# A change to a kernel

A Trainium2 kernel in raw Bass. Each change is traced through the code before it is run; then its result is given, and at the end why.

## The inputs

From the reference program:

~~~python
kernel_name = 'mk_decoder_postln_d4_seqx_r8_5ed7bc'
~~~

The reference program's inputs, by name, type and shape:

~~~text
x: float32 [16, 256, 128]
ctx_1024: float32 [16, 64, 128]
mask_BxS2_bk0: bool [16, 64]
mask_BxS_bk0: bool [16, 256]
mask_Bx1x1xS2_ff0: float32 [16, 1, 1, 64]
L0_attn_W_f: float32 [128, 128]
L0_attn_b_f: float32 [128]
L0_attn_W_i: float32 [128, 128]
L0_attn_b_i: float32 [128]
L0_attn_W_h: float32 [128, 128]
L0_attn_b_h: float32 [128]
L0_xattn_Wq: float32 [128, 128]
L0_xattn_Wkv: float32 [256, 128]
L0_xattn_Wout: float32 [128, 128]
L0_xattn_bout: float32 [128]
L0_ffn_clip_x: float32 [1]
L0_ffn_clip_down: float32 [1]
L0_ffn_w_gate: float32 [352, 128]
L0_ffn_w_up: float32 [352, 128]
L0_ffn_w_down: float32 [128, 352]
L1_attn_Wq: float32 [128, 128]
L1_attn_bq: float32 [128]
L1_attn_Wk: float32 [128, 128]
L1_attn_bk: float32 [128]
L1_attn_Wv: float32 [128, 128]
L1_attn_bv: float32 [128]
L1_attn_Wo: float32 [128, 128]
L1_attn_bo: float32 [128]
L1_xattn_Wq: float32 [128, 1024]
L1_xattn_Wkv: float32 [128, 2048]
L1_xattn_Wout: float32 [1024, 128]
L1_xattn_bout: float32 [128]
L1_ffn_gate_w: float32 [8, 128]
L1_ffn_ln_w: float32 [128]
L1_ffn_ln_b: float32 [128]
L1_ffn_fc1s: float32 [8, 512, 128]
L1_ffn_b1s: float32 [8, 512]
L1_ffn_fc2s: float32 [8, 128, 512]
L1_ffn_b2s: float32 [8, 128]
L2_attn_in_proj: float32 [128, 64]
L2_attn_out_proj: float32 [64, 128]
L2_attn_frequencies: float32 [64]
L2_attn_decays: float32 [64]
L2_attn_ss_W: float32 [128, 128]
L2_attn_ss_b: float32 [128]
L2_attn_gate_W: float32 [128, 128]
L2_attn_gate_b: float32 [128]
L2_attn_fin_W: float32 [128, 128]
L2_attn_fin_b: float32 [128]
L2_xattn_Wq: float32 [128, 128]
L2_xattn_bq: float32 [128]
L2_xattn_Wk: float32 [128, 128]
L2_xattn_bk: float32 [128]
L2_xattn_Wv: float32 [128, 128]
L2_xattn_bv: float32 [128]
L2_xattn_Wo: float32 [128, 128]
L2_xattn_bo: float32 [128]
L2_ffn_rhs: float32 [128, 128]
L3_attn_Wq: float32 [128, 128]
L3_attn_bq: float32 [128]
L3_attn_Wk: float32 [128, 128]
L3_attn_bk: float32 [128]
L3_attn_Wv: float32 [128, 256]
L3_attn_bv: float32 [256]
L3_attn_Wg: float32 [128, 256]
L3_attn_bg: float32 [256]
L3_attn_Wo: float32 [256, 128]
L3_attn_bo: float32 [128]
L3_xattn_cq_w: float32 [128, 128]
L3_xattn_cq_b: float32 [128]
L3_xattn_ck_w: float32 [128, 128]
L3_xattn_ck_b: float32 [128]
L3_xattn_cv_w: float32 [128, 128]
L3_xattn_cv_b: float32 [128]
L3_xattn_co_w: float32 [128, 128]
L3_xattn_co_b: float32 [128]
L3_xattn_co_g: float32 [128]
L3_xattn_co_be: float32 [128]
L3_xattn_sq_w: float32 [128, 128]
L3_xattn_sq_b: float32 [128]
L3_xattn_sk_w: float32 [128, 128]
L3_xattn_sk_b: float32 [128]
L3_xattn_sv_w: float32 [128, 128]
L3_xattn_sv_b: float32 [128]
L3_xattn_so_w: float32 [128, 128]
L3_xattn_so_b: float32 [128]
L3_xattn_so_g: float32 [128]
L3_xattn_so_be: float32 [128]
L3_xattn_fi_w: float32 [128, 512]
L3_xattn_fi_b: float32 [512]
L3_xattn_fo_w: float32 [512, 128]
L3_xattn_fo_b: float32 [128]
L3_xattn_fo_g: float32 [128]
L3_xattn_fo_be: float32 [128]
L3_ffn_w1_w: float32 [512, 128]
L3_ffn_w1_s: float32 [512]
L3_ffn_w2_w: float32 [512, 128]
L3_ffn_w2_s: float32 [512]
L3_ffn_h1_w: float32 [512, 512]
L3_ffn_h1_s: float32 [512]
L3_ffn_h2_w: float32 [512, 512]
L3_ffn_h2_s: float32 [512]
L3_ffn_w3_w: float32 [128, 512]
L3_ffn_w3_s: float32 [128]
~~~

## The kernel

This version passes the check below. Parts that the changes do not touch are left out, as marked.

~~~python
from contextlib import ExitStack
import numpy as np
import concourse.bass as bass
from concourse import mybir
ALU = mybir.AluOpType
ACT = mybir.ActivationFunctionType
AX = mybir.AxisListType.X
F32 = mybir.dt.float32
BF16 = mybir.dt.bfloat16
U32 = mybir.dt.uint32
I32 = mybir.dt.int32
U8 = mybir.dt.uint8
P = 128
B, S, D = 16, 256, 128
KV = 64
H, DK = 16, 8
TOK = B * S
G = 2
T = G * S
NT = T // P
ITERS = B // G
# ... lines 22 to 26 left out
class Signals:
    def __init__(self, ctx, nc, name, **steps):
        self.name, self.sem, self.place, self.total, self.next = name, {}, {}, {}, {}
        for engine, names in steps.items():
            names = names.split()
            self.sem[engine] = ctx.enter_context(nc.semaphore(f"{name}_{engine}"))
            self.total[engine], self.next[engine] = len(names), 0
            for i, step in enumerate(names):
                self.place[engine, step] = i
    def up(self, engine, step):
        assert self.place[engine, step] == self.next[engine], (self.name, engine, step)
        self.next[engine] = (self.next[engine] + 1) % self.total[engine]
        return self.sem[engine], 1
    def done(self, engine, step, n):
        return self.sem[engine], n * self.total[engine] + self.place[engine, step] + 1
# ... lines 42 to 72 left out
MAGIC = 1.5 * 2.0 ** 23
QMAX = 127.0
INNER = 352
CH = 3
QG = 2 * CH + 1
TINY = 1e-30
class WeightQuant:
    def __init__(self, ctx, nc, mem, natural, scales):
        self.mem, self.natural, self.scales = mem, natural, scales
        self.sig = Signals(ctx, nc, "weights", dve="max min max_d min_d amax scale inv norm norm_d magic whole",
                           pe="first second", act="copy0 copy1 copy2")
    def dve(self, dve):
        m, sg, nat, sc = self.mem, self.sig, self.natural, self.scales
# ... lines 86 to 94 left out
        dve.tensor_scalar(sc[:, 0, :], sc[:, 1, :], TINY, 1.0 / QMAX, ALU.max, ALU.mult).then_inc(*sg.up("dve", "scale"))
# ... lines 96 to 102 left out
        dve.tensor_scalar(nat, nat, MAGIC, None, ALU.add).then_inc(*sg.up("dve", "magic"))
        dve.wait_ge(*sg.done("dve", "magic", 0))
        dve.tensor_scalar(nat, nat, -MAGIC, None, ALU.add).then_inc(*sg.up("dve", "whole"))
    def pe(self, pe):
        m, sg = self.mem, self.sig
        pe.wait_ge(*sg.done("dve", "whole", 0))
        for c in range(QG + CH):
            bank = (m.S[0], m.S[1])[c // 8]
            mm = pe.transpose(bank[:, (c % 8) // 4, (c % 4) * P:(c % 4 + 1) * P],
                              self.natural[:, c * P:(c + 1) * P], m.ident)
            if c == 7:
                mm.then_inc(*sg.up("pe", "first"))
        mm.then_inc(*sg.up("pe", "second"))
    def act(self, act):
        m, sg = self.mem, self.sig
        act.wait_ge(*sg.done("pe", "first", 0))
        for half in range(2):
            act.activation(m.whole[:, 4 * half:4 * half + 4, :].rearrange("p c k -> p (c k)"),
                           m.S[0][:, half, :], ACT.Copy).then_inc(*sg.up("act", f"copy{half}"))
        act.wait_ge(*sg.done("pe", "second", 0))
        act.activation(m.whole[:, 8:10, :].rearrange("p c k -> p (c k)"), m.S[1][:, 0, 0:2 * P], ACT.Copy)\
           .then_inc(*sg.up("act", "copy2"))
class GlobalScale:
    def __init__(self, ctx, nc, name, buf, clip):
        self.buf, self.clip = buf, clip
        self.sig = Signals(ctx, nc, name, dve="max min amax product scale inv", pool="all", act="sigmoid")
    def act(self, act):
        act.activation(self.buf[:, 3:4], self.clip, ACT.Sigmoid).then_inc(*self.sig.up("act", "sigmoid"))
# ... lines 131 to 135 left out
    def dve(self, dve, source, negated=False):
        b, sg = self.buf, self.sig
        first, second = source if negated else (source, source)
        dve.tensor_reduce(b[:, 0:1], first, AX, ALU.max).then_inc(*sg.up("dve", "max"))
# ... lines 140 to 145 left out
        dve.tensor_tensor(b[:, 4:5], b[:, 2:3], b[:, 3:4], ALU.mult).then_inc(*sg.up("dve", "product"))
        dve.wait_ge(*sg.done("dve", "product", 0))
        dve.tensor_scalar(b[:, 4:5], b[:, 4:5], 1.0 / QMAX, None, ALU.mult).then_inc(*sg.up("dve", "scale"))
# ... lines 149 to 151 left out
def quantise(dve, sig, n, source, work, whole, inv):
    dve.tensor_scalar(work, source, inv, QMAX, ALU.mult, ALU.min).then_inc(*sig.up("dve", "q1"))
    dve.wait_ge(*sig.done("dve", "q1", n))
    dve.tensor_scalar(work, work, -QMAX - 1.0, MAGIC, ALU.max, ALU.add).then_inc(*sig.up("dve", "q2"))
    dve.wait_ge(*sig.done("dve", "q2", n))
    dve.tensor_scalar(whole, work, -MAGIC, None, ALU.add).then_inc(*sig.up("dve", "q3"))
# ... lines 158 to 168 stand in the diff
                          self.xscale.buf[:, 4:5].broadcast_to([P, 2 * CH]), ALU.mult)\
           .then_inc(*self.setup.up("dve", "scales"))
        dve.memset(m.hmax[:, :], 0.0).then_inc(*self.setup.up("dve", "run"))
# ... lines 172 to 213 stand in the diff
        self.setup = Signals(ctx, nc, "down_setup", dve="scale")
    def dve_setup(self, dve):
        dve.tensor_tensor(self.mem.downscale[:, :], self.wscales[:, 0, QG:QG + 1], self.hscale.buf[:, 4:5], ALU.mult)\
           .then_inc(*self.setup.up("dve", "scale"))
        dve.wait_ge(*self.setup.done("dve", "scale", 0))
SEG, DIL = 64, 4
SEGS = S // SEG
NEAR = SEG // DIL
PAIRS = 8
EXPERTS = 8
# ... lines 224 to 227 left out
FC = FF // P
class Choice:
    CHUNKS = 4
    def __init__(self, ctx, nc, mem, probs, tri, bits, iota, token, block):
        self.mem, self.probs, self.tri, self.bits = mem, probs, tri, bits
        self.iota, self.token, self.block = iota, token, block
        self.setup = Signals(ctx, nc, "choice_setup", dve="ones tri ones_f expert0 expert1 level turned_block same probs all_levels",
# ... lines 235 to 246 left out
    def dve(self, dve):
# ... lines 248 to 251 left out
        bank = m.Z[:, 0:n]
# ... lines 253 to 265 left out
        for it in range(BITS):
# ... lines 267 to 283 left out
        before, total, scan, out = (x.rearrange("p (t e) -> p t e", e=EXPERTS) for x in work)
# ... lines 285 to 323 left out
        dve.tensor_scalar(hi, hi, MAGIC, None, ALU.add).then_inc(*rk.up("dve", "hi1"))
        dve.wait_ge(*rk.done("dve", "hi1", 0))
        dve.tensor_scalar(hi, hi, -MAGIC, None, ALU.add).then_inc(*rk.up("dve", "hi"))
# ... lines 327 to 353 left out
        dve.tensor_copy(m.slots, m.PT[:, 1, 0:32]).then_inc(*rk.up("dve", "slots"))
# ... lines 355 to 365 left out
        for it in range(BITS):
# ... lines 367 to 394 left out
class Experts:
# ... lines 396 to 398 left out
        self.mem, self.w1, self.b1, self.w2, self.b2, self.gain, self.shift = mem, w1, b1, w2, b2, gain, shift
        self.rows, self.total = rows, total
# ... lines 401 to 406 left out
    def hidden(self, e, c):
        return self.mem.wide_q[:, FC * (e % 2) + c, :]
    def pool(self, pool, slots_ready, rows_ready):
# ... lines 410 to 417 left out
        def root(e):
            pool.wait_ge(*tk.done("dve", f"aggr{NT - 1}", e))
            pool.tensor_tensor(m.rstd[:, :], m.moments[:, :, 1], m.eps4[:, :], ALU.add).then_inc(*tk.up("pool", "eps"))
            pool.wait_ge(*tk.done("pool", "eps", e))
            pool.tensor_tensor(m.rstd[:, :], m.rstd[:, :], m.minus_half[:, :], ALU.pow).then_inc(*tk.up("pool", "rstd"))
# ... lines 423 to 442 left out
    def pe(self, pe):
# ... lines 444 to 451 left out
        def hidden(e):
            pe.wait_ge(*tk.done("act", "out", e))
            for c in range(FC):
                if e >= 1:
                    pe.wait_ge(*hd.done("act", f"g{c}", e - 1))
                pe.matmul(m.S[c // 2][:, c % 2, :], self.w1[:, e * FF + c * P:e * FF + (c + 1) * P], m.chosen[e % 2],
                          start=True, stop=True).then_inc(*hd.up("pe", f"h{c}"))
# ... lines 459 to 477 left out
    def act(self, act):
# ... lines 479 to 485 left out
        def gelu(e):
            if e >= 2:
                act.wait_ge(*rs.done("pe", "o", e - 2))
            for c in range(FC):
                act.wait_ge(*hd.done("pe", f"h{c}", e))
                act.activation(self.hidden(e, c), m.S[c // 2][:, c % 2, :], ACT.Gelu_apprx_tanh,
                               bias=self.b1[:, e * FC + c:e * FC + c + 1]).then_inc(*hd.up("act", f"g{c}"))
# ... lines 493 to 536 left out
PAD = P + S
class LongKernel:
    def __init__(self, ctx, nc, mem, w, stored):
        self.mem, self.w, self.stored = mem, w, stored
        self.sig = Signals(ctx, nc, "long_kernel", pe="k", act="decay rate env sin",
                           dve="freq arg turns turns2 r1 r2 r3 abs quarter modes prod zero k")
    def act(self, act):
        w, m, sg = self.w, self.mem, self.sig
        act.activation(m.modes[:, 0:1], w["decays"], ACT.Exp).then_inc(*sg.up("act", "decay"))
        act.wait_ge(*sg.done("act", "decay", 0))
        act.activation(m.modes[:, 1:2], m.modes[:, 0:1], ACT.Copy, scale=-1.0).then_inc(*sg.up("act", "rate"))
        act.wait_ge(*sg.done("act", "rate", 0))
        act.activation(m.mode_env[:, :], w["steps"], ACT.Exp, scale=m.modes[:, 1:2]).then_inc(*sg.up("act", "env"))
        act.wait_ge(*sg.done("dve", "quarter", 0))
        act.activation(m.mode_arg[:, :], m.mode_arg[:, :], ACT.Sin).then_inc(*sg.up("act", "sin"))
    def dve(self, dve):
        w, m, sg = self.w, self.mem, self.sig
# ... lines 554 to 559 left out
        dve.tensor_scalar(turns, arg, 1.0 / TWO_PI, MAGIC, ALU.mult, ALU.add).then_inc(*sg.up("dve", "turns"))
        dve.wait_ge(*sg.done("dve", "turns", 0))
        dve.tensor_scalar(turns, turns, -MAGIC, None, ALU.add).then_inc(*sg.up("dve", "turns2"))
# ... lines 563 to 577 left out
    def pe(self, pe):
        m, sg = self.mem, self.sig
        pe.wait_ge(*sg.done("dve", "prod", 0))
        pe.matmul(m.Z[:, 0:S], m.mode_prod[:, :], m.mode_arg[:, :], start=True, stop=True).then_inc(*sg.up("pe", "k"))
    def sync(self, sp, dst):
        sp.wait_ge(*self.sig.done("dve", "k", 0))
        sp.dma_start(dst.rearrange("(h l) -> h l", l=PAD), self.mem.kernel_pad[:, :]).then_inc(self.stored, 16)
HALF = 64
# ... lines 586 to 588 left out
class Convolution:
    def __init__(self, ctx, nc, mem, kernel, result):
        self.mem, self.kernel, self.result = mem, kernel, result
        self.loaded = [ctx.enter_context(nc.semaphore(f"toeplitz{i}")) for i in range(BUFFERS)]
        self.stored = [ctx.enter_context(nc.semaphore(f"conv_stored{i}")) for i in range(2)]
        self.sig = Signals(ctx, nc, "conv", pe=each(LOADS, "c"), act=each(LOADS, "out"), dve=each(LOADS, "out"))
    def load(self, sp, n):
        for hb in range(2):
            first = (HALF * hb + 8 * n) * PAD + P - HALF + 1
            rows = bass.AP(self.kernel.tensor, first, [[1, HALF], [PAD, 8], [1, S]])
            sp.dma_start(self.mem.toeplitz[n % BUFFERS][HALF * hb:HALF * hb + HALF, :, :], rows).then_inc(self.loaded[n % BUFFERS], 16)
    def store(self, sp, n):
        sp.wait_ge(*self.sig.done("act", f"out{n}", 0))
        sp.wait_ge(*self.sig.done("dve", f"out{n}", 0))
        for hb in range(2):
            rows = bass.AP(self.result.tensor, (HALF * hb + 8 * n) * ROW, [[S, P], [4 * ROW, 2], [1, S]])
            sp.dma_start(rows, self.mem.conv_rows[n % 2][:, hb, :].rearrange("p (i t) -> p i t", i=2)).then_inc(self.stored[n % 2], 16)
    def fetch(self, sp, at, dst, loaded):
        rows = bass.AP(self.result.tensor, at * T, [[ROW, P], [1, T]])
# ... lines 608 to 626 left out
    def act(self, act, n):
        m, i = self.mem, n % 4
        act.wait_ge(*self.sig.done("pe", f"c{n}", 0))
        if n >= 2:
            act.wait_ge(self.stored[n % 2], 32 * (n // 2))
        act.activation(m.conv_rows[n % 2][:, 0, :], m.banks[0][:, i, :], ACT.Copy).then_inc(*self.sig.up("act", f"out{n}"))
    def dve(self, dve, n):
        m, i = self.mem, n % 4
        dve.wait_ge(*self.sig.done("pe", f"c{n}", 0))
        if n >= 2:
            dve.wait_ge(self.stored[n % 2], 32 * (n // 2))
        dve.tensor_copy(m.conv_rows[n % 2][:, 1, :], m.banks[1][:, i, :]).then_inc(*self.sig.up("dve", f"out{n}"))
# ... lines 639 to 641 left out
def weave(ahead, behind, ticks, lag=LAG):
    for _ in range(lag):
        next(ahead)
    done, counts = object(), [lag, 0]
    live = [(1, behind), (0, ahead)]
    while live:
        for pair in list(live):
# ... lines 649 to 660 left out
    for rest in (near, far):
# ... lines 662 to 675 left out
    def up(self, engine, step):
        clock = self.clock
        assert self.place[engine, step] == clock.next[engine], (engine, step)
        clock.next[engine] = (clock.next[engine] + 1) % clock.total[engine]
        return clock.sem[engine], 1
    def done(self, engine, step, it):
        return self.clock.sem[engine], it * self.clock.total[engine] + self.place[engine, step] + 1
# ... lines 683 to 693 left out
class LaneNorm:
# ... lines 695 to 697 left out
        self.sig = Section(clock, dve=tile_steps("stats", "aggr", "scaled"), pool="eps rstd", **steps)
        self.halves = [("first_", slice(0, T // 2), range(0, NT // 2)), ("", slice(T // 2, T), range(NT // 2, NT))]
    def tokens(self, i):
        return self.lane.heads[:, i, :] if self.in_heads else self.lane.bank[:, 3, i * P:(i + 1) * P]
    def dve(self, dve, n, z_ready):
        m, sg = self.lane, self.sig
        dve.wait_ge(*z_ready)
        for i in range(NT):
            dve.bn_stats(m.stats[:, i, :], self.tokens(i)).then_inc(*sg.up("dve", f"stats{i}"))
# ... lines 707 to 717 left out
        m, sg = self.lane, self.sig
# ... lines 719 to 723 left out
    def pe(self, pe, n, meanwhile=None):
        m, sg = self.lane, self.sig
        yield
        if meanwhile is not None:
            meanwhile()
        m.keep_busy(pe, m.bank[:, 1, :], m.name + " norm")
        for (half, _, tiles), bank in zip(self.halves, (0, 1)):
            pe.wait_ge(*sg.done("dve", f"scaled{tiles[-1]}", n))
            for k, i in enumerate(tiles):
                mm = pe.transpose(m.bank[:, bank, k * P:(k + 1) * P], m.xs[:, i, :], m.ident)
            mm.then_inc(*sg.up("pe", half + "features"))
        yield
    def act(self, act, n, gain=None, shift=None, out=None):
        m, sg = self.lane, self.sig
        out = m.xf[:, :] if out is None else out
        yield
        for (half, cols, _), bank in zip(self.halves, (0, 1)):
# ... lines 741 to 753 left out
        self.sig = Section(clock, pe="z")
        self.loaded = clock.loaded
    def sync(self, sp, source, at):
        rows = bass.AP(source.tensor, at * T * D, [[D, P], [P * D, NT], [1, D]])
        sp.dma_start(self.lane.heads[:, :, :], rows).then_inc(self.loaded, 16)
    def pe(self, pe, n, x):
        m, sg = self.lane, self.sig
        pe.wait_ge(self.loaded, 16 * n + 16)
        for i in range(NT):
            out = m.bank[:, 3, i * P:(i + 1) * P]
            pe.matmul(out, x[:, i * P:(i + 1) * P], m.ident, start=True, stop=False)
            mm = pe.matmul(out, m.ident, m.heads[:, i, :], start=False, stop=True)
        mm.then_inc(*sg.up("pe", "z"))
        yield
# ... lines 768 to 772 left out
        self.sig = Section(clock, pe="turned", act="stored")
    def pe(self, pe, n, xs_ready):
        m = self.lane
        pe.wait_ge(*xs_ready)
        for q in range(2):
            for hb in range(2):
                rows = slice(HALF * hb, HALF * hb + HALF)
                mm = pe.matmul(m.bank[rows, 2, q * NT * HALF:(q + 1) * NT * HALF], self.reverse[:, HALF - HALF * q:P - HALF * q],
                               m.xs[:, :, rows], start=True, stop=True)
        mm.then_inc(*self.sig.up("pe", "turned"))
        yield
    def act(self, act, n, tokens):
        act.wait_ge(*self.sig.done("pe", "turned", n))
        act.activation(tokens.rearrange("p (e q d) -> p q e d", q=2, d=HALF),
                       self.lane.bank[:, 2, :].rearrange("p (q e d) -> p q e d", q=2, d=HALF), ACT.Copy).then_inc(*self.sig.up("act", "stored"))
        yield
# ... lines 789 to 791 left out
        self.sig = Section(clock, pool="x", dve="q1 q2 q3 resid", pe="product z")
# ... lines 793 to 795 left out
    def dve(self, dve, n, h):
        m, sg = self.lane, self.sig
        quantise(dve, sg, n, h, m.quant_work, m.whole_h[:, :, :], self.hscale.buf[:, 5:6])
        yield
        dve.wait_ge(*sg.done("pool", "x", n))
        dve.wait_ge(*sg.done("pe", "product", n))
        dve.scalar_tensor_tensor(out=m.sum, in0=m.bank[:, 0, :], scalar=m.downscale, in1=m.sum,
                                 op0=ALU.mult, op1=ALU.add).then_inc(*sg.up("dve", "resid"))
        yield from idle(2)
    def pe(self, pe, n):
        m, sg = self.lane, self.sig
# ... lines 807 to 827 left out
        self.sig = Section(clock, pe="q k v vd " + each(G, "scores", "peaks", "turned", "out", "back") + " "
                                     + each(G, "dil_scores", "dil_peaks", "dil_turned", "dil_out", "dil_sum") + " z",
                           act="q v0 v1 biased " + each(G, "exp", "copied") + " " + each(G, "dil_exp", "end", "middle"),
                           dve="keys0 keys1 keys2 keys3 dil0 dil1 dil2 dil3 vd0 vd1 "
                               + each(G, "max0_", "max1_", "query0_", "query1_", "recip", "norm") + " "
                               + each(G, "dil_max0_", "dil_max1_", "dil_query0_", "dil_query1_", "dil_recip", "dil_weight",
# ... lines 834 to 846 left out
        m, sg, w = self.lane, self.sig, self.w
        bank = m.bank
# ... lines 849 to 963 left out
        m, sg = self.lane, self.sig
        bank = m.bank
# ... lines 966 to 1001 left out
        m, sg = self.lane, self.sig
        bank = m.bank
# ... lines 1004 to 1070 left out
        self.lane, self.w, self.bias = lane, w, bias
# ... lines 1072 to 1074 left out
        self.sig = Section(clock, pool="ctx qmask kmask",
                           pe="q0 q1 q2 q3 q4 q5 q6 q7 k0 k1 v0 v1 w0 w1 scores0 scores1 "
                              + " ".join(f"first{u} second{u} out{u}" + (f" scores{u + 2}" if u + 2 < NT else "") for u in range(NT)),
                           act="biased q0 q2 q4 q6 v0 v1 w00 w01 exp0 "
                               + " ".join(f"copy0_{u} copy1_{u}" + (f" exp{u + 1}" if u + 1 < NT else "") for u in range(NT)),
                           dve="q1 q3 q5 q7 k00 k01 k10 k11 w10 w11 " + order)
    TICKS = 5 + 2 * NT + 1
    def pool(self, pool, n, words, mask_words, mask_ready):
        m, sg = self.lane, self.sig
# ... lines 1084 to 1090 left out
        m, sg, w = self.lane, self.sig, self.w
        bank, beside = m.bank, m.beside
# ... lines 1093 to 1103 left out
        for kind, at, first in (("k", 0, 0), ("v", PAIRS * P, 2)):
# ... lines 1105 to 1173 left out
        m, sg = self.lane, self.sig
        bank = m.bank
# ... lines 1176 to 1207 left out
        m, sg = self.lane, self.sig
        bank = m.bank
# ... lines 1210 to 1255 left out
class LaneGate:
    def __init__(self, clock, lane, w):
        self.lane, self.w = lane, w
        self.sig = Section(clock, pe="logits", dve="max sub sum recip prob", act="exp", pool="gates save")
    def view(self, x):
        return x.rearrange("p (t e) -> p t e", e=EXPERTS)
    def pe(self, pe, n, x_ready):
        m = self.lane
        m.keep_busy(pe, m.bank[:, 2, :], "gate")
        m.beside["free"] = False
        pe.wait_ge(*x_ready)
        for i in range(NT):
            mm = pe.matmul(m.bank[:, 2, i * EXPERTS:(i + 1) * EXPERTS], m.xf[:, i * P:(i + 1) * P], self.w,
                           start=True, stop=True)
        mm.then_inc(*self.sig.up("pe", "logits"))
        yield
    def act(self, act, n):
        m, sg = self.lane, self.sig
        act.wait_ge(*sg.done("dve", "sub", n))
        act.activation(m.gate[:, :], m.gate[:, :], ACT.Exp).then_inc(*sg.up("act", "exp"))
        yield
    def dve(self, dve, n):
        m, sg = self.lane, self.sig
        logits, gate = self.view(m.bank[:, 2, 0:NT * EXPERTS]), self.view(m.gate[:, :])
# ... lines 1280 to 1292 left out
        m, sg = self.lane, self.sig
# ... lines 1294 to 1303 left out
        self.sig = Section(clock, pe="gate ss z", act="gate ss biased", dve="product")
# ... lines 1305 to 1309 left out
    def pe(self, pe, n, x):
        m, sg, w = self.lane, self.sig, self.w
        pe.matmul(m.bank[:, 1, :], w["gate"], x, start=True, stop=True).then_inc(*sg.up("pe", "gate"))
        pe.wait_ge(self.loaded, 16 * n + 16)
        pe.matmul(m.bank[:, 2, :], w["ss"], m.af[:, :], start=True, stop=True).then_inc(*sg.up("pe", "ss"))
        yield
        pe.wait_ge(*sg.done("act", "biased", n))
        pe.wait_ge(*sg.done("dve", "product", n))
        summed(pe, m.bank[:, 3, :], ((m.resid, m.ident), (m.work[2], w["fin"]))).then_inc(*sg.up("pe", "z"))
    def act(self, act, n, xf_ready):
        m, sg = self.lane, self.sig
        for j, part in ((1, "gate"), (0, "ss")):
            act.wait_ge(*sg.done("pe", part, n))
            act.activation(m.work[j], m.bank[:, 2 - j, :], ACT.Gelu, bias=self.cols[part]).then_inc(*sg.up("act", part))
        act.wait_ge(*xf_ready)
        act.activation(m.resid[:, :], m.xf[:, :], ACT.Identity, bias=self.cols["fin"]).then_inc(*sg.up("act", "biased"))
        yield
    def dve(self, dve, n):
        m, sg = self.lane, self.sig
        yield
        dve.wait_ge(*sg.done("act", "ss", n))
        dve.tensor_tensor(m.work[2], m.work[0], m.work[1], ALU.mult).then_inc(*sg.up("dve", "product"))
# ... lines 1332 to 1337 left out
        self.sig = Section(clock, pool="blank", pe="q " + each(G, "scores", "peaks", "turned", "out", "back") + " z_tokens z",
                           act="q " + each(G, "exp", "copied") + " af",
                           dve="keys0 keys1 keys2 keys3 " + each(G, "v") + " "
                               + each(G, "max0_", "max1_", "query0_", "query1_", "recip", "norm"))
    def context(self, pe, n, w, ctx_ready):
        m, sg = self.lane, self.early
# ... lines 1344 to 1350 left out
        m, sg = self.lane, self.sig
        bank = m.bank
# ... lines 1353 to 1408 left out
        m, sg = self.lane, self.sig
# ... lines 1410 to 1435 left out
        m, sg = self.lane, self.sig
        bank = m.bank
# ... lines 1438 to 1478 left out
        self.sig = Section(clock, pe="f i h z", act="abs_f abs_i exp_f exp_i log_f log_i gate_f gate_i sig_h",
                           dve="min_f min_i sp_f sp_i diff min_h g u input " + each(G, "scan"))
    def pe(self, pe, n, x_ready):
        m, sg = self.lane, self.sig
        pe.wait_ge(*x_ready)
        for j, gate in enumerate("fih"):
            pe.matmul(m.bank[:, j, :], self.w[gate], m.xf[:, :], start=True, stop=True).then_inc(*sg.up("pe", gate))
        yield from idle(2)
        pe.wait_ge(*sg.done("dve", f"scan{G - 1}", n))
        summed(pe, m.bank[:, 3, :], ((m.xf, m.ident), (m.states, m.ident))).then_inc(*sg.up("pe", "z"))
        yield from idle(2)
# ... lines 1490 to 1540 left out
class TokenQuant:
# ... lines 1542 to 1590 left out
    def act(self, act, n):
        m, sg = self.lane, self.sig
        act.wait_ge(*sg.done("pe", "x", n))
        act.activation(m.whole_x[:, :], m.bank[:, 0, :], ACT.Copy).then_inc(*sg.up("act", "x"))
        yield from idle(2)
    def z_ready(self, n):
        return self.sig.done("pe", "z", n)
HV = 2 * DK
class Retention:
# ... lines 1600 to 1680 left out
    def act(self, act, n):
# ... lines 1682 to 1685 left out
        for i in range(2):
            act.activation(m.retvals[:, 2 * i:2 * i + 2, :, 0:HV],
                           bank[:, i, :].rearrange("p (t h e) -> p t h e", t=2, e=HV), ACT.Copy).then_inc(*sg.up("act", f"v{i}"))
        act.wait_ge(*sg.done("pe", "g", n))
        for i in range(2):
            act.activation(m.work[i], bank[:, 2 + i, :], ACT.Silu, bias=self.cols[f"g{i}"]).then_inc(*sg.up("act", f"g{i}"))
        act.wait_ge(*sg.done("pe", "kt", n))
        act.activation(m.xs[:, 0:G, :].rearrange("p b d -> p (b d)"), bank[:, 0, 0:G * P], ACT.Copy).then_inc(*sg.up("act", "kt"))
# ... lines 1694 to 1697 left out
        for i in range(NT):
            yield
            act.wait_ge(*sg.done("pe", f"out{i}", n))
            act.activation(m.retT[:, :].rearrange("p (r q) -> p r q", r=4), bank[:, :, 0:P], ACT.Copy).then_inc(*sg.up("act", f"copied{i}"))
# ... lines 1702 to 1711 left out
    def pool(self, pool, n):
        m, sg = self.lane, self.sig
        bias = self.v_bias.rearrange("p (h e) -> p h e", e=HV).unsqueeze(1).broadcast_to([P, 2, H, HV])
        yield
        for i in range(2):
            pool.wait_ge(*sg.done("act", f"v{i}", n))
            vals = m.retvals[:, 2 * i:2 * i + 2, :, 0:HV]
            pool.tensor_tensor(vals, vals, bias, ALU.add).then_inc(*sg.up("pool", f"v{i}"))
# ... lines 1720 to 1801 left out
class SelfLayer:
# ... lines 1803 to 1810 left out
    def pe(self, pe, n, x_ready, biased_ready):
# ... lines 1812 to 1867 left out
        summed(pe, bank[:, 3, :], ((m.resid, m.ident), (m.af, w["o"]))).then_inc(*sg.up("pe", "z"))
    def act(self, act, n):
        m, sg = self.lane, self.sig
        bank = m.bank
        for i, (part, dst) in enumerate((("k", m.af), ("q", m.qf))):
            act.wait_ge(*sg.done("pe", part, n))
            act.activation(dst[:, :], bank[:, i, :], ACT.Identity, bias=self.cols[part]).then_inc(*sg.up("act", part))
# ... lines 1875 to 1878 left out
        for k in range(len(self.ORDER)):
# ... lines 1880 to 1885 left out
            act.activation(m.outT[:, 0:S], bank[:, 0, 0:S], ACT.Copy).then_inc(*sg.up("act", f"copied{k}"))
            yield from idle(2)
        act.wait_ge(*sg.done("pe", "z_tokens", n))
        act.activation(m.af[:, :], bank[:, 0, :], ACT.Identity, bias=self.cols["v"]).then_inc(*sg.up("act", "af"))
# ... lines 1890 to 1926 left out
class FeedForward:
# ... lines 1928 to 1930 left out
    def pe(self, pe, n, x_ready, biased_ready):
        m, sg = self.lane, self.sig
        pe.wait_ge(*x_ready)
        for c in range(FC):
            pe.matmul(m.bank[:, c, :], self.w1[:, c * P:(c + 1) * P], m.xf[:, :], start=True, stop=True)\
              .then_inc(*sg.up("pe", f"h{c}"))
        yield
        pe.wait_ge(*biased_ready)
        pe.wait_ge(*sg.done("act", f"g{FC - 1}", n))
        summed(pe, m.bank[:, 3, :], ((m.resid, m.ident), *((m.work[c], self.w2[:, c * D:(c + 1) * D]) for c in range(FC))))\
            .then_inc(*sg.up("pe", "z"))
    def act(self, act, n):
        m, sg = self.lane, self.sig
        for c in range(FC):
            act.wait_ge(*sg.done("pe", f"h{c}", n))
            act.activation(m.work[c], m.bank[:, c, :], ACT.Gelu, bias=self.b1[:, c:c + 1]).then_inc(*sg.up("act", f"g{c}"))
        yield
# ... lines 1948 to 1960 left out
    def dve(self, dve, n, xs_ready):
        m, sg = self.lane, self.sig
        dve.wait_ge(*xs_ready)
        dve.tensor_tensor(m.xs[:, :, :], m.xs[:, :, :], self.by_tile(self.gain), ALU.mult).then_inc(*sg.up("dve", "gained"))
        dve.wait_ge(*self.kept.done("pool", "kept", n))
        dve.wait_ge(*sg.done("dve", "gained", n))
        dve.tensor_tensor(m.heads[:, :, :], m.xs[:, :, :], m.xo[:, :].rearrange("p (t d) -> p t d", d=P), ALU.add)\
           .then_inc(*sg.up("dve", "sum"))
# ... lines 1969 to 2020 left out
    def dve(self, dve, n):
        m, sg = self.lane, self.sig
        for c in range(FC):
            dve.wait_ge(*sg.done("act", f"silu{c}", n))
            dve.scalar_tensor_tensor(out=m.hidden[0][c], in0=m.bank[:, 2 * (c % 2) + 1, :],
                                     scalar=self.scale[:, FC + c:FC + c + 1], in1=m.hidden[1][c],
                                     op0=ALU.mult, op1=ALU.mult).then_inc(*sg.up("dve", f"up{c}"))
            if c % 2:
                yield
        yield from idle(self.TICKS - 2)
# ... lines 2031 to 2034 left out
def decoder(nc, dram, out):
    with ExitStack() as ctx:
        m = Memory()
        def sb(name, shape, dt=F32):
            return ctx.enter_context(nc.sbuf_tensor(name, shape, dt))
        def sem(name):
            return ctx.enter_context(nc.semaphore(name))
# ... lines 2042 to 2076 left out
        for group in ("wX", "wY", "wG", "wT", "wU", "wS"):
            for name, (a, n) in offsets(WEIGHTS[group])[0].items():
                w[name] = packs[group][:, a:a + n]
            width = offsets(WEIGHTS[group])[1]
            spare_columns = packs[group][:, width:] if group == "wY" else None
            packs[group] = packs[group][:, 0:width]
            if group == "wY":
# ... lines 2084 to 2089 left out
        m.segflat = sb("segvals", [P, G * SEGS * 144 + 16])
        m.dilflat = sb("dilvals", [P, G * P + 16])
        m.whole = sb("whole", [P, QG + CH, P], BF16)
        m.whole_x = sb("whole_x", [P, T], BF16)
        m.whole_h = sb("whole_h", [P, CH, T], BF16)
# ... lines 2095 to 2100 stand in the diff
        both_weights = weights[:, :, :].rearrange("p a c -> p (a c)")
        m.toeplitz = [x.rearrange("p (c t) -> p c t", t=S) for x in
                      (both_weights[:, 0:2048], both_weights[:, 2048:4096], m.keys[:, :, :].rearrange("p b c -> p (b c)"), spread[:, 0:2048],
                       flat[:, 4096:6144], flat[:, 6144:8192])]
        m.conv_rows = [m.wide_q[:, 2 * i:2 * i + 2, :] for i in range(2)]
# ... lines 2106 to 2108 left out
        m.gate = sb("gate", [P, NT * EXPERTS])
        m.gsmall = sb("gsmall", [P, NT])
        gates_all = sb("gates_all", [P, TOK // P * EXPERTS])
        m.flags = m.whole_x[:, :].rearrange("p (i n) -> p i n", i=2)
        m.ones_b, m.tri_b = m.whole_h[:, 0, 0:P], m.whole_h[:, 0, P:2 * P]
        m.level, m.ones_f = smalls[:, 96:120].rearrange("p (a e) -> p a e", e=EXPERTS), smalls[:, 128:128 + TILES]
        gate_blocks, cross_keys = m.gates[:, :, :].rearrange("p a t -> p (a t)"), m.keys[:, :, :].rearrange("p b c -> p (b c)")
# ... lines 2116 to 2261 left out
        far.smax, far.rsum, far.carrier = smalls[:, 164:180], smalls[:, 180:196], smalls[:, 232:233]
        far.prob, far.probT = [weights[:, 2 + i, :] for i in range(2)], [spread[:, 3584:4096], m.states[:, :]]
        far.wide_q, far.wide_o = m.wide_q, m.wide_o
        far.wide_k = m.gates[:, 0:4, :].rearrange("p a t -> p (a t)").rearrange("p (c b j k) -> p c b j k", b=G, j=2, k=KV)
        far.wide_v = m.gates[:, 4:6, :].rearrange("p a (c k) -> p (a c) k", k=P)
# ... lines 2267 to 2269 left out
        far.gate, far.gsmall, far.big = m.gate, m.gsmall, 2.0 ** 100
        lead = Memory()
        lead.keep_busy, lead.name = keep_busy, "lead"
        lead.bank, lead.ident, lead.eps4, lead.minus_half, lead.carry = far.bank, m.ident, m.eps4, m.minus_half, carry
        lead.whole, lead.whole_h, lead.downscale, lead.sum = m.whole, m.whole_h, m.downscale[:, 0:1], turned_out[:, :]
        lead.quant_work = weights[:, 2:4, :].rearrange("p a c -> p (a c)")[:, 0:CH * T].rearrange("p (c t) -> p c t", t=T)
        lead.xf, lead.xs = near.xf, m.big[:, 0, 0:T].rearrange("p (t d) -> p t d", d=P)
        lead.stats, lead.moments, lead.rstd, lead.carrier = far.stats, far.moments, far.rstd, far.carrier
        def halves(lane, start, width, source=None):
            source = lane.smalls if source is None else source
            return lambda i: source[:, start + i % 2 * width:start + (i % 2 + 1) * width]
        for lane in lanes:
            lane.reteps, lane.retvar, lane.retrstd = halves(lane, 64, H), halves(lane, 96, H), halves(lane, 128, H)
            lane.retsquare = halves(lane, 0, 2 * D, lane.work[4])
        const = Signals(ctx, nc, "const", dve="vals0 vals1 ones00 ones01 ones10 ones11 start_bias bv_end bv_mid peaks local_bias dil_bias dil_ones0 dil_ones1",
                        pool="minus_half eps4 segs qones kones " + " ".join(f"seg{g}" for g in range(G * SEGS)))
        kernel_stored = sem("kernel_stored")
        ready_g = Signals(ctx, nc, "ready_g", pe="row",
                          dve="ones3 blank mask high rest middle rest2 low diagonal all_ones row area state area2 state2 vals1 vals2 ret_ones0 self_ones0 "
                              "ret_ones1 self_ones1 val_ones00 val_ones01 val_ones10 val_ones11 keys2 keys3 w3")
        masks_loaded = sem("masks_loaded")
        NG = 9
        quant = WeightQuant(ctx, nc, m, w["natural"], wscales)
        xscale = GlobalScale(ctx, nc, "xscale", xbuf, col["clip_x"])
        hscale = GlobalScale(ctx, nc, "hscale", hbuf, col["clip_h"])
        up = QuantUp(ctx, nc, m, xscale, wscales)
# ... lines 2296 to 2332 left out
        def tokens(buffer, i, it):
            return buffer[:, bass.ds(it * 2 * T + i * T, T)]
        def lane_pool(pool, i, it):
# ... lines 2336 to 2338 left out
            pool.tensor_copy(lane.xf[:, :], m.x_all[:, at]).then_inc(*g.group.up("pool", "xf"))
            for k in range(2):
                pool.tensor_copy(lane.ctxd[:, :, k, :], m.ctx_all[:, words].rearrange("p (b k) -> p b k", k=KV))\
                    .then_inc(*g.group.up("pool", f"ctx{k}"))
            pool.tensor_copy(lane.maskrow.rearrange("p b k -> p (b k)"), maskbands[:, words]).then_inc(*g.group.up("pool", "mask"))
            pool.tensor_copy(lane.maskcol, w["maskcol"][:, bass.ds(it * 2 * G + i * G, G)]).then_inc(*g.group.up("pool", "maskcol"))
# ... lines 2345 to 2426 left out
        first = []
# ... lines 2428 to 2436 left out
        def first_pool(pool, i, it):
            g, lane = first[i], starts[i]
            words = bass.ds(it * 2 * G * KV + i * G * KV, G * KV)
            pool.tensor_copy(lane.xf[:, :], m.x_all[:, bass.ds(it * 2 * T + i * T, T)]).then_inc(*g.group.up("pool", "xf"))
            for k in range(2):
                pool.tensor_copy(lane.ctxd[:, :, k, :], m.ctx_all[:, words].rearrange("p (b k) -> p b k", k=KV))\
                    .then_inc(*g.group.up("pool", f"ctx{k}"))
# ... lines 2444 to 2574 left out
        def end_act(act, i):
            for it in PAIR:
                yield
                yield from ends[i].norm.act(act, it, out=m.x_all[:, end_tokens(i, it)])
# ... lines 2579 to 2586 left out
                if it:
                    dve.wait_ge(*g.turn.sig.done("pe", "turned", it - 1))
                next(steps)
                yield
                yield
# ... lines 2592 to 2597 stand in the diff
            sp.dma_start(packs["wA"][:, :], dram["wA"]).then_inc(loaded["wA"], 16)
            sp.dma_start(packs["wX"], dram["wX"]).then_inc(loaded["wX"], 16)
            sp.dma_start(m.x_all[:, :], dram["xT"]).then_inc(loaded["x"], 16)
            sp.dma_start(cols[:, :], dram["cols"]).then_inc(loaded["cols"], 16)
            sp.dma_start(mode_pack, dram["modes"]).then_inc(loaded["modes"], 16)
# ... lines 2603 to 2606 left out
            for g in first:
                sp.wait_ge(*g.norm[1].sig.done("act", "out", ITERS // 2 - 1))
            sp.dma_start(packs["wY"], dram["wY"]).then_inc(saved, 16)
            def load_masks(it):
                source = dram["masks"].tensor
                sp.dma_start(far.mask_raw[:, 0:T], bass.AP(source, it * T, [[TOK + CTX, 1], [1, T]])).then_inc(masks_loaded, 16)
                sp.dma_start(far.mask_raw[:, T:], bass.AP(source, it * G * KV + TOK, [[TOK + CTX, 1], [1, G * KV]]))\
                  .then_inc(masks_loaded, 16)
            def store_rows(it):
# ... lines 2616 to 2620 left out
                sp.dma_start(bass.AP(rows_dram.tensor, it * T * Experts.ROW + D, [[Experts.ROW, P], [P * Experts.ROW, NT], [1, EXPERTS]]),
                             m.gate[:, :].rearrange("p (i e) -> p i e", e=EXPERTS)).then_inc(saved, 16)
# ... lines 2623 to 2629 left out
            sp.wait_ge(*far_gate.sig.done("pool", "gates", ITERS - 1))
# ... lines 2631 to 2661 left out
            with sp.Fori(1, ITERS // 2) as it:
# ... lines 2663 to 2665 left out
            for g in part:
                sp.wait_ge(*g.norm[NG - 1].sig.done("act", "out", ITERS // 2 - 1))
            sp.dma_start(out, m.x_all[:, :]).then_inc(stored, 16)
            sp.wait_ge(stored, 16)
        @block.gpsimd
        def _(pool):
            pool.memset(m.minus_half[:, :], -0.5).then_inc(*const.up("pool", "minus_half"))
            pool.memset(m.eps4[:, :], EPS).then_inc(*const.up("pool", "eps4"))
            pool.wait_ge(*const.done("pool", "eps4", 0))
            pool.wait_ge(loaded["x"], 16)
            pool.wait_ge(loaded["ctx"], 16)
            with pool.Fori(0, ITERS // 2) as it:
                weave(first_pool(pool, 0, it), first_pool(pool, 1, it), first_ticks, 0)
            xscale.pool(pool)
            pool.memset(m.segflat[:, :], 0.0).then_inc(*const.up("pool", "segs"))
            hscale.pool(pool)
            pool.wait_ge(*const.done("pool", "segs", 0))
            pool.memset(far.qmask, 1.0).then_inc(*const.up("pool", "qones"))
            pool.memset(far.kmask, -far.big).then_inc(*const.up("pool", "kones"))
            for g in range(G * SEGS):
                pool.tensor_copy(near.segvals[:, g, :].rearrange("p (c j e) -> p c j e", j=2, e=9)[:, :, :, 8],
                                 m.half2.unsqueeze(1).broadcast_to([P, 8, 2])).then_inc(*const.up("pool", f"seg{g}"))
            pool.wait_ge(*const.done("pool", f"seg{G * SEGS - 1}", 0))
            middle(pool, lead_pool, near_pool, far_pool)
            experts.pool(pool, choice.rank.done("dve", "slots", 0), (saved, 16 + 48 * ITERS))
# ... lines 2691 to 2696 left out
            with pool.Fori(0, ITERS // 2) as it:
                weave(lane_pool(pool, 0, it), lane_pool(pool, 1, it), ticks)
        @block.tensor
        def _(pe):
            pe.wait_ge(loaded["wA"], 16)
            long_kernel.pe(pe)
            pe.wait_ge(*const.done("dve", "start_bias", 0))
            with pe.Fori(0, ITERS // 2) as it:
                weave(first_pe(pe, 0, it), first_pe(pe, 1, it), first_ticks, 0)
            for g in first:
# ... lines 2707 to 2714 stand in the diff
            pe.wait_ge(loaded["b2"], 16)
            experts.pe(pe)
            weave(end_pe(pe, 0), end_pe(pe, 1), end_ticks, 2)
            for g in ends:
                pe.wait_ge(*g.turn.sig.done("act", "stored", ITERS // 2 - 1))
# ... lines 2720 to 2727 left out
            with pe.Fori(0, ITERS // 2) as it:
                weave(lane_pe(pe, 0, it), lane_pe(pe, 1, it), ticks)
        @block.scalar
        def _(act):
            act.wait_ge(loaded["cols"], 16)
            act.wait_ge(loaded["modes"], 16)
            long_kernel.act(act)
            with act.Fori(0, ITERS // 2) as it:
                weave(first_act(act, 0, it), first_act(act, 1, it), first_ticks, 0)
# ... lines 2737 to 2745 stand in the diff
            weave(end_act(act, 0), end_act(act, 1), end_ticks, 2)
            for n in range(LOADS):
                conv.act(act, n)
            for i in range(2):
                act.wait_ge(conv.stored[i], 16 * LOADS)
            act.wait_ge(loaded["wG"], 16)
            with act.Fori(0, ITERS // 2) as it:
                weave(lane_act(act, 0, it), lane_act(act, 1, it), ticks)
        @block.vector
        def _(dve):
# ... lines 2756 to 2760 left out
            for i, lane in enumerate(starts):
                dve.memset(lane.vals[:, :, :], 0.0).then_inc(*const.up("dve", f"vals{i}"))
            dve.wait_ge(*const.done("dve", "vals1", 0))
            for i, lane in enumerate(starts):
                for b in range(G):
                    dve.tensor_copy(lane.vals[:, b, 0:144].rearrange("p (c j e) -> p c j e", j=2, e=9)[:, :, :, 8],
                                    m.half2.unsqueeze(1).broadcast_to([P, 8, 2])).then_inc(*const.up("dve", f"ones{i}{b}"))
            dve.tensor_scalar(start_bias, w["spare4x"], -1.0, None, ALU.mult).then_inc(*const.up("dve", "start_bias"))
            with dve.Fori(0, ITERS // 2) as it:
# ... lines 2770 to 2772 left out
            dve.tensor_scalar(bv2[:, 0:1], col["l1_bv"], 1.5, None, ALU.mult).then_inc(*const.up("dve", "bv_end"))
            dve.tensor_scalar(bv2[:, 1:2], col["l1_bv"], 1.75, None, ALU.mult).then_inc(*const.up("dve", "bv_mid"))
            quant.dve(dve)
            for g in first:
# ... lines 2777 to 2788 stand in the diff
            dve.scalar_tensor_tensor(out=near.local_bias, in0=w["head4y"], scalar=col["l1_bk"], in1=w["spare4y"],
                                     op0=ALU.mult, op1=ALU.subtract).then_inc(*const.up("dve", "local_bias"))
            dve.scalar_tensor_tensor(out=biases[:, 4:].rearrange("p (j k) -> p j k", j=4), in0=w["head4y"].unsqueeze(2).broadcast_to([P, 4, SEG]), scalar=col["l1_bk"],
                                     in1=w["spare_dil"].rearrange("p (j k) -> p j k", j=4),
                                     op0=ALU.mult, op1=ALU.subtract).then_inc(*const.up("dve", "dil_bias"))
            for b in range(G):
                dve.tensor_copy(near.dilvals[:, b, :].rearrange("p (c g e) -> p c g e", g=2 * SEGS, e=DK + 1)[:, :, :, DK],
                                w["mask8"].unsqueeze(1).broadcast_to([P, 8, 2 * SEGS])).then_inc(*const.up("dve", f"dil_ones{b}"))
            dve.wait_ge(*const.done("dve", "dil_ones1", 0))
            middle(dve, lead_dve, near_dve, far_dve)
            dve.wait_ge(loaded["wD"], 16)
            dve.wait_ge(*far_gate.sig.done("pool", "save", ITERS - 1))
# ... lines 2801 to 2805 left out
            for before, part, step, rest in (("mask", mask_parts[0], "high", "rest"),
                                             ("rest", mask_parts[1], "middle", "rest2"),
# ... lines 2808 to 2810 left out
                if rest:
                    dve.wait_ge(*ready_g.done("dve", step, 0))
                    dve.tensor_tensor(m.ctxmask, m.ctxmask, part, ALU.subtract).then_inc(*ready_g.up("dve", rest))
# ... lines 2814 to 2816 left out
            dve.tensor_scalar(diagonal, m.ident, wscales[:, 0, 2 * CH:QG], None, ALU.mult).then_inc(*ready_g.up("dve", "diagonal"))
# ... lines 2818 to 2850 left out
def pack(inputs):
    a = {k: np.asarray(v) for k, v in inputs.items()}
    head = np.arange(P) // DK
    seg = (np.arange(S) // SEG).reshape(2, P).T
# ... lines 2855 to 2889 left out
    pair = np.arange(P) ^ 1
# ... lines 2891 to 2960 left out
~~~

## The check

Each version is built for the chip and then run in the instruction-level simulator with its race detector on. The run must end, and the outputs must be finite and agree with the reference within bounds. A version can fail by a data race, a semaphore race, a deadlock, NaN or inf, wrong values, a read of memory that it has not written, or a refusal by the build. The simulator fills memory that was never written with NaN and refuses most reads of bytes that still belong to an earlier tile.

## Change 1, to the kernel above

~~~diff
--- before.py
+++ after.py
@@ -158,11 +158,13 @@
 class QuantUp:
     def __init__(self, ctx, nc, mem, xscale, wscales):
         self.mem, self.xscale, self.wscales = mem, xscale, wscales
-        self.setup = Signals(ctx, nc, "up_setup", dve="scales run negative")
-        self.sig = Signals(ctx, nc, "up", pe="p0 p1 p2", act="s0 s1 s2 save",
-                           dve="q1 q2 q3 u0 n0 u1 n1 u2 n2")
+        self.setup = Signals(ctx, nc, "up_setup", dve="scales run negative magic")
+        self.sig = Signals(ctx, nc, "up", pe="p0 p1 p2", act="whole s0 s1 s2", dve="u0 n0 u1 n1 u2 n2")
+        self.ahead = Signals(ctx, nc, "up_ahead", dve="clipped shifted")
     def rows(self, c):
         return min(P, INNER - c * P)
+    def pair(self, c):
+        return (self.mem.S[0], self.mem.S[1], self.mem.PT)[c]
     def dve_setup(self, dve):
         m = self.mem
         dve.tensor_tensor(m.upscale[:, 0:2 * CH], self.wscales[:, 0, 0:2 * CH],
@@ -172,42 +174,60 @@
         dve.wait_ge(*self.setup.done("dve", "scales", 0))
         dve.tensor_scalar(m.upscale[:, 2 * CH:3 * CH], m.upscale[:, CH:2 * CH], -1.0, None, ALU.mult)\
            .then_inc(*self.setup.up("dve", "negative"))
-        dve.wait_ge(*self.setup.done("dve", "negative", 0))
-    def dve(self, dve, n, xslice):
+        dve.memset(m.minus_magic[:, :], -MAGIC).then_inc(*self.setup.up("dve", "magic"))
+        dve.wait_ge(*self.setup.done("dve", "magic", 0))
+    def dve(self, dve, tokens, hidden):
         m, sg = self.mem, self.sig
-        quantise(dve, sg, n, xslice, m.resid[:, :], m.whole_x[:, :], self.xscale.buf[:, 5:6])
-        for c in range(CH):
+        def bounded(n):
+            if n:
+                dve.wait_ge(*sg.done("act", "whole", n - 1))
+            dve.tensor_scalar(m.resid[:, :], tokens(n), self.xscale.buf[:, 5:6], QMAX, ALU.mult, ALU.min)\
+               .then_inc(*self.ahead.up("dve", "clipped"))
+            dve.wait_ge(*self.ahead.done("dve", "clipped", n))
+            dve.tensor_scalar(m.resid[:, :], m.resid[:, :], -QMAX - 1.0, MAGIC, ALU.max, ALU.add)\
+               .then_inc(*self.ahead.up("dve", "shifted"))
+        def product(n, c):
             r = self.rows(c)
+            bank, gate = self.pair(c)[0:r, 1, :], m.gates[0:r, c, :]
             dve.wait_ge(*sg.done("act", f"s{c}", n))
-            bank = (m.S[0], m.S[1], m.PT)[c][0:r, 1, :]
-            dve.memset(m.carrier["dve"][:, 1 + c:2 + c], 0.0)
-            dve.tensor_tensor_reduce(out=m.gates[0:r, 3 + c, :], in0=bank, in1=m.gates[0:r, c, :],
+            if n:
+                dve.wait_ge(*sg.done("dve", f"n{c}", n - 1))
+            dve.tensor_tensor_reduce(out=hidden(n)[0:r, c, :], in0=bank, in1=gate,
                                      scale=m.upscale[0:r, CH + c:CH + c + 1], scalar=m.hmax[0:r, c:c + 1],
                                      op0=ALU.mult, op1=ALU.max, accum_out=m.hmax[0:r, c:c + 1])\
                .then_inc(*sg.up("dve", f"u{c}"))
             dve.wait_ge(*sg.done("dve", f"u{c}", n))
-            dve.memset(m.carrier["dve"][:, 4 + c:5 + c], 0.0)
-            dve.tensor_tensor_reduce(out=m.gates[0:r, c, :], in0=bank, in1=m.gates[0:r, c, :],
+            dve.tensor_tensor_reduce(out=gate, in0=bank, in1=gate,
                                      scale=m.upscale[0:r, 2 * CH + c:2 * CH + c + 1], scalar=m.hmax[0:r, CH + c:CH + c + 1],
                                      op0=ALU.mult, op1=ALU.max, accum_out=m.hmax[0:r, CH + c:CH + c + 1])\
                .then_inc(*sg.up("dve", f"n{c}"))
+        bounded(0)
+        for n in range(ITERS):
+            if n + 1 < ITERS:
+                bounded(n + 1)
+            for c in range(CH):
+                product(n, c)
     def pe(self, pe, n):
         m, sg = self.mem, self.sig
-        pe.wait_ge(*sg.done("dve", "q3", n))
+        pe.wait_ge(*sg.done("act", "whole", n))
         for c in range(CH):
-            pair, r = (m.S[0], m.S[1], m.PT)[c], self.rows(c)
+            pair, r = self.pair(c), self.rows(c)
+            if n:
+                pe.wait_ge(*sg.done("dve", f"n{c}", n - 1))
             pe.matmul(pair[0:r, 0, :], m.whole[:, c, 0:r], m.whole_x[:, :], start=True, stop=True)
             pe.matmul(pair[0:r, 1, :], m.whole[:, CH + c, 0:r], m.whole_x[:, :], start=True, stop=True)\
               .then_inc(*sg.up("pe", f"p{c}"))
-    def act(self, act, n, hslice):
+    def act(self, act, n):
         m, sg = self.mem, self.sig
+        act.wait_ge(*self.ahead.done("dve", "shifted", n))
+        if n:
+            act.wait_ge(*sg.done("pe", "p2", n - 1))
+        act.activation(m.whole_x[:, :], m.resid[:, :], ACT.Identity, bias=m.minus_magic[:, 0:1]).then_inc(*sg.up("act", "whole"))
         for c in range(CH):
             r = self.rows(c)
             act.wait_ge(*sg.done("pe", f"p{c}", n))
-            act.activation(m.gates[0:r, c, :], (m.S[0], m.S[1], m.PT)[c][0:r, 0, :], ACT.Silu,
+            act.activation(m.gates[0:r, c, :], self.pair(c)[0:r, 0, :], ACT.Silu,
                            scale=m.upscale[0:r, c:c + 1]).then_inc(*sg.up("act", f"s{c}"))
-        act.wait_ge(*sg.done("dve", "n2", n))
-        act.activation(hslice, m.gates[:, 3:6, :], ACT.Copy).then_inc(*sg.up("act", "save"))
 class QuantDown:
     def __init__(self, ctx, nc, mem, hscale, wscales):
         self.mem, self.hscale, self.wscales = mem, hscale, wscales
@@ -2095,6 +2115,7 @@
         m.upscale = sb("upscale", [P, 3 * CH])
         m.downscale = sb("downscale", [P, 1])
         m.hmax = sb("hmax", [P, 2 * CH])
+        m.minus_magic = sb("minus_magic", [P, 1])
         xbuf, hbuf = sb("xscale", [P, 6]), sb("hscale", [P, 6])
         wscales = sb("wscales", [P, 2, QG + 1])
         spread = sb("spread", [P, 4096])
@@ -2592,6 +2613,8 @@
         ticks, end_ticks, first_ticks = [], [], []
         def group(buffer, it):
             return buffer[:, bass.ds(it * T, T)]
+        def hidden_part(n):
+            return m.big[:, :, n * T:(n + 1) * T]
         block = ctx.enter_context(nc.Block())
         @block.sync
         def _(sp):
@@ -2707,8 +2730,8 @@
                 pe.wait_ge(*g.norm[1].sig.done("act", "out", ITERS // 2 - 1))
             quant.pe(pe)
             pe.wait_ge(*quant.sig.done("act", "copy2", 0))
-            with pe.Fori(0, ITERS) as it:
-                up.pe(pe, it)
+            for n in range(ITERS):
+                up.pe(pe, n)
             middle(pe, lead_pe, near_pe, far_pe)
             choice.pe(pe)
             pe.wait_ge(loaded["wE"], 16)
@@ -2737,9 +2760,9 @@
             quant.act(act)
             xscale.act(act)
             hscale.act(act)
-            act.wait_ge(*up.setup.done("dve", "negative", 0))
-            with act.Fori(0, ITERS) as it:
-                up.act(act, it, m.big[:, :, bass.ds(it * T, T)])
+            act.wait_ge(*up.setup.done("dve", "magic", 0))
+            for n in range(ITERS):
+                up.act(act, n)
             act.wait_ge(*const.done("pool", f"seg{G * SEGS - 1}", 0))
             middle(act, lead_act, near_act, far_act)
             experts.act(act)
@@ -2777,12 +2800,10 @@
                 dve.wait_ge(*g.norm[1].sig.done("act", "out", ITERS // 2 - 1))
             xscale.dve(dve, m.x_all[:, :])
             up.dve_setup(dve)
-            with dve.Fori(0, ITERS) as it:
-                up.dve(dve, it, group(m.x_all, it))
+            up.dve(dve, lambda n: m.x_all[:, n * T:(n + 1) * T], hidden_part)
             dve.wait_ge(*up.sig.done("dve", "n2", ITERS - 1))
             hscale.dve(dve, (m.hmax[:, 0:CH], m.hmax[:, CH:]), negated=True)
             down.dve_setup(dve)
-            dve.wait_ge(*up.sig.done("act", "save", ITERS - 1))
             dve.wait_ge(*const.done("pool", f"seg{G * SEGS - 1}", 0))
             dve.wait_ge(saved, 16)
             dve.memset(near.peaks_all, 0.0).then_inc(*const.up("dve", "peaks"))
~~~

### Trace

1. The hunks in order.
 - Signals: `up_setup` gains `magic`. `up` becomes act `whole s0 s1 s2` (4 per trip) and dve `u0 n0 u1 n1 u2 n2` (6 per trip). A new semaphore `up_ahead` carries `clipped shifted`. `pair(c)` names S[0], S[1], PT.
 - `dve_setup`: memset of `m.minus_magic`, then a wait on `magic`.
 - `dve`: `bounded(n+1)` runs before the products of n. The hidden products go straight into `m.big`. The carrier memsets go.
 - `pe`: waits on `whole`, and on `n{c}` of the previous trip.
 - `act`: makes `whole_x` from `resid`. The copy `save` goes.
 - Allocation of `minus_magic`, and `hidden_part`.
 - Three `Fori` loops become Python loops of ITERS = 8, and the wait on `save` goes.

2. Setup. DVE issues `scales`, `run`, `negative`, `magic`, the order of the declaration, so the assert in `up` holds. `done("dve","magic",0)` is 4. ACT waits for the same 4 before its loop, so `minus_magic` is written before its first read, and so is `upscale`. The `run` memset of `hmax` is covered by it.

3. Does ACT give the same whole numbers? DVE leaves clip(x)+MAGIC in fp32 `resid`. `ACT.Identity` with bias -MAGIC forms one fused multiply-add in fp32, as the Trainium skill page on ScalarE says, and the difference is an integer of magnitude up to 128. That is exact in bf16. The bias is a [P,1] fp32 SBUF operand, legal there.

4. `resid` by hand. `bounded(0)` has no wait, clips, waits ahead 1, shifts to ahead 2. ACT trip 0 waits ahead 2 and writes `whole_x`, act = 1. `bounded(1)` waits `whole` 0 = 1, then overwrites `resid`. At n = 4, `bounded(4)` waits act 3*4+1 = 13, after ACT has read `resid` of trip 3. `bounded(7)` waits 25. The second write in place waits on `clipped`. The next clip follows the `shifted` of the trip before through ACT. Nothing unordered.

5. `whole_x`. ACT trip n waits `p2` of n-1, pe = 3(n-1)+3, so PE has finished reading. PE trip n waits `whole` n. For n = 7: ACT waits pe 21, PE waits act 29. Closed both ways.

6. PSUM. For n >= 1 PE waits `n{c}` of n-1: for c = 0, 6(n-1)+2; for c = 2, 6(n-1)+6. The last reader of the second bank is `n{c}`. The reader of the first bank is `s{c}`, which DVE awaited before `u{c}`. So both banks are free when PE writes. T = 512 fp32 fills one 2 KiB bank, so ACT on half 0 and PE or DVE on half 1 are in different banks. On trip 0 PE has waited for `copy2` = 3, after ACT read S[0] and S[1].

7. `gates`. ACT `s{c}` of n waits `p{c}` of n, which PE issued only after `n{c}` of n-1. That chain covers both the read by `u{c}` and the in-place write by `n{c}`. Within a trip DVE waits `s{c}`, then `u{c}`, before overwriting `gate`. Ordered.

8. `hmax`. `u{c}` of n reads its column from n-1. DVE waited on `u{c}` of n-1 then, and now waits `n{c}` of n-1 for n >= 1; that also serves the second column. The scalar operand is therefore complete. The final `hscale` read waits `n2` of 7, which is 48 = 8*6.

9. Is there a cycle? At DVE trip n, `bounded(n+1)` needs ACT `whole` n. ACT reaches that after `s2` of n-1, already awaited by DVE, and after `p2` of n-1. PE trip n-1 needs `whole` of n-1 and `n{c}` of n-2. Every need points backwards. At n = 7 no `bounded` is issued, and ahead ends at 16. No deadlock, and each wait has one incrementing engine.

10. The removed wait on `save`. `m.big` is now written by DVE, and its reader `quantise` is on DVE, behind `n2` = 48. ACT used to wait for `n2` before `save`. Now its last wait in the loop is `p2` of 7. May ACT in `middle` write `gates` (`far.wide_v` lies there) while DVE still runs `n2`? ACT then waits for the last `seg`. Pool issues the `seg` copies after `hscale.pool(pool)`, whose body is left out; the pool step `all` needs DVE's `hscale` reductions, which follow the wait on 48. So the `seg` wait orders ACT behind `n2`, provided the omitted body waits on them as its step names suggest. PE never had that wait before and loses none.

11. The first DVE write into `m.big` against phase-one users. It follows `s0` of 0, so ACT and PE are beyond their first loops and `quant`. Pool has passed its first loop if `xscale` awaited `all`. Ordered.

12. Rows. `rows(2)` = 352-256 = 96, so DVE writes only `big[0:96, 2, :]`. The old copy wrote all 128 partitions, taking partitions 96-127 from `gates[96:128, 5, :]`, which the removed products did not write either. `quantise` in the lead lane has output `whole_h[:, :, :]`, all partitions. Who writes `big[96:128, 2, :]` now? No printed line does. Earlier aliases of `big` and the matmul that reads `whole_h` (807-827) are left out. If that matmul takes only the first 96 partitions, the pad never reaches a sum. If it takes 128, NaN times a zero weight would matter. The question stays open.

13. Removed carrier memsets. They wrote scratch columns with no increment and no wait of their own. The waits on `s{c}` and `u{c}` remain directly before each reduce. No printed line reads those columns.

14. Space grows by one [P,1] fp32 tensor plus one semaphore. The total cannot be formed from the printed lines. Other references to `save` or `q3` of `up` are not printed.

15. Forecast. All new cross-engine orders close, with no cycle. The riskiest access is the full-height read of `big` at chunk 2, partitions 96-127, for which the printed lines give no writer; it would show as NaN or an unwritten read. The old version's products likewise left the source of its pad unwritten, and the up matmuls slice by `rows(c)`, which favours a reader that ignores the pad. For the riskiest synchronised access, ACT's reuse of `gates` after the loop, the closing line is the wait on the last `seg`. A pass is the more likely result, with step 12 as the main doubt.

Verdict before the run: it passes the check (chance of passing: 62 in 100).

### Result

The version read memory that it had not written, or went out of bounds.

~~~text
RuntimeError: Attempt to read data for sbuf tensor big (id: 29) accessed memory that's partially uninitialized
~~~

## Trying a fix

Step 12 found the place: the unwritten bytes of `big` are most likely its `big[96:128, 2, :]`, which the removed `save` copy filled. A repair must write that pad; zeroing it after `s2` of trip 0 keeps the direct products and the phase-one ordering.

~~~diff
--- before.py
+++ after.py
@@ -159,5 +159,5 @@
     def __init__(self, ctx, nc, mem, xscale, wscales):
         self.mem, self.xscale, self.wscales = mem, xscale, wscales
-        self.setup = Signals(ctx, nc, "up_setup", dve="scales run negative magic")
+        self.setup = Signals(ctx, nc, "up_setup", dve="scales run negative magic pad")
         self.sig = Signals(ctx, nc, "up", pe="p0 p1 p2", act="whole s0 s1 s2", dve="u0 n0 u1 n1 u2 n2")
         self.ahead = Signals(ctx, nc, "up_ahead", dve="clipped shifted")
@@ -191,4 +191,6 @@
             bank, gate = self.pair(c)[0:r, 1, :], m.gates[0:r, c, :]
             dve.wait_ge(*sg.done("act", f"s{c}", n))
+            if n == 0 and r < P:
+                dve.memset(m.big[r:P, c, 0:TOK], 0.0).then_inc(*self.setup.up("dve", "pad"))
             if n:
                 dve.wait_ge(*sg.done("dve", f"n{c}", n - 1))
@@ -208,4 +210,5 @@
             for c in range(CH):
                 product(n, c)
+        dve.wait_ge(*self.setup.done("dve", "pad", 0))
     def pe(self, pe, n):
         m, sg = self.mem, self.sig
~~~

Only `rows(2)` = 96 is below P, so one memset fills partitions 96 to 127 of chunk 2 for all eight groups, and `pad` = 5 is awaited before any read. The wait on `magic` stays 4. Zeros quantise to zero. The remaining risk is an unprinted alias of `big` still in use in its later columns, or a second fault behind the first. No space is added, so a pass is likely. Chance of passing: 85 in 100.

The patched version passed the check.

The run confirms that the unwritten bytes lay in partitions 96 to 127 of chunk 2. The patch cures the fault, since the pad now holds defined zeros, though the patched version was not run on a chip. The direct products all stay; the price is one extra DVE `memset` and a wait. `dve_setup` is another place for the zeroing, if no earlier use of `big` is still open there. The final wait on `pad` was not tested alone. Writing the pad is not the only possible repair, as the try has it: the printed lines do not show whether the readers could leave those partitions out instead.

## Why change 1 failed

The check refuses most reads of bytes that the run has not written, this one among them, whatever their values later do. Before the change the full-height `save` copy protected the pad; its own source passed the same rule, so other code had filled it. Harm on a chip is unclear: stale bytes would be read, and the down matmul that shows whether they reach a sum is left out.

The trace in hindsight. Step 12 had the hole but asked only whether the later matmul takes the pad. The likely first reader comes before it: the first `tensor_scalar` in `quantise`, whose chain ends in the full-height `whole_h[:, :, :]` that the step itself quoted.

Step 15 then discounted the hole with two weak arguments. The old products left the source pad unwritten, but the old copy read `m.gates[:, 3:6, :]` at full height and passed, so that pad held written bytes. The slices by `rows(c)` belong to the up matmuls, which read `whole` and `whole_x`, and say nothing of a reader of `big`. The patched version leaves that question aside by giving the pad a writer.

The counts in steps 4 to 8 (13, 25, 21, 29, 48) recount correctly.

To carry over. When a full-height copy is replaced by direct writes of `[0:r]` rows, list the partitions that only the copy filled, and look for the first instruction of any engine that reads them, before asking whether their values matter.
